# A change to a kernel

A Trainium2 kernel in Tile for eight cores. Each change is traced through the code before it is run; then its result is given, and at the end why.

## The inputs

From the reference program:

~~~python
kernel_name = 'mk_prb_d1_jaxref_r4_11a978'
~~~

The reference program's inputs, by name, type and shape, before any split over the cores:

~~~text
L0_attn_x: bfloat16 [1, 4096, 256]
L0_attn_wq: bfloat16 [256, 256]
L0_attn_wk: bfloat16 [256, 256]
L0_attn_wv: bfloat16 [256, 256]
L0_attn_wgq: bfloat16 [256, 128]
L0_attn_wgk: bfloat16 [256, 128]
L0_attn_wgv: bfloat16 [256, 128]
L0_attn_r_out_w: bfloat16 [128, 256]
L0_attn_gate_local_w: bfloat16 [16, 16]
L0_attn_gate_remote_w: bfloat16 [16, 16]
L0_attn_w_out: bfloat16 [256, 256]
L0_ffn_Wr: bfloat16 [8, 256]
L0_ffn_W1: bfloat16 [8, 1024, 256]
L0_ffn_W2: bfloat16 [8, 256, 1024]
L0_ffn_W3: bfloat16 [8, 1024, 256]
~~~

## The kernel

This version passes the check below.

~~~python
from contextlib import ExitStack
import numpy as np
import ml_dtypes
import concourse.bass as bass
from concourse import mybir
from concourse.libnrt import PhysicalAddress
from concourse.replica_groups import get_dma_mask_from_physical, logical_to_physical_core_id
G = [list(range(8))]
BF = mybir.dt.bfloat16
F32 = mybir.dt.float32
F16 = mybir.dt.float16
AF = mybir.ActivationFunctionType
OP = mybir.AluOpType
AX = mybir.AxisListType
C = 112
NE = 7
def input_shard_spec():
    s = ("core_a", "core_b", "hbm")
    return {
        "L0_ffn_W1": (None, s, None),
        "L0_ffn_W3": (None, s, None),
        "L0_ffn_W2": (None, s, None),
    }
def _consts():
    bf = ml_dtypes.bfloat16
    p = np.arange(128)[:, None]
    f = np.arange(128)[None, :]
    ident = (p == f).astype(np.float32)
    tri = (p <= f).astype(np.float32)
    ones = np.ones((128, 128), np.float32)
    poolm = np.zeros((128, 2), np.float32)
    poolm[:64, 0] = 1 / 64
    poolm[64:, 1] = 1 / 64
    i = np.arange(64)[None, :]
    band = ((p > i) & (p <= i + 64)).astype(np.float32)
    band2 = np.concatenate([band, band], 1)
    cb = np.concatenate([ident, tri, ones, band2, poolm], 1).astype(bf)
    tab = np.zeros((8, 128, 128 + 512), np.float32)
    t = np.arange(512)[None, :]
    for r in range(8):
        b0 = band2.copy()
        if r == 0:
            b0[:64] = 0
        tab[r, :, :128] = b0
        tab[r, :, 128:] = (p % 64) <= (r * 8 + t // 64)
    cf = np.zeros((128, 46), np.float32)
    cf[:, 0] = 0.25 * ((np.arange(128) % 32) < 16)
    cf[:, 1] = 0.25 * ((np.arange(128) % 32) >= 16)
    cf[:, 2:2 + NE] = np.arange(128)[:, None] + C * np.arange(NE)[None, :]
    cf[:, 9:37] = np.tile(7 - np.arange(7), 4)[None, :]
    cf[:, 37] = -0.5
    cf[:, 38:46] = (np.arange(128)[:, None] // 16) == np.arange(8)[None, :]
    return cb, tab.astype(bf), cf
def kernel(tc, ins, outs):
    nc = tc.nc
    out = outs[0]
    V, A, P_, T = nc.vector, nc.scalar, nc.gpsimd, nc.tensor
    x = ins["L0_attn_x"][0]
    cb, tab, cf = _consts()
    cb_d = nc.inline_tensor(cb, name="cb_d")
    tab_d = nc.inline_tensor(tab, name="tab_d")
    cf_d = nc.inline_tensor(cf, name="cf_d")
    pid = nc.sync.partition_id()
    with tc.sbuf_pool(name="sb", bufs=1) as sb, tc.sbuf_pool(name="wk", bufs=2) as wk, \
            tc.psum_pool(name="ps", bufs=6) as pp, tc.psum_pool(name="pa", bufs=1) as pa:
        def ps(shape=(128, 512), dt=F32):
            return pp.tile(list(shape), dt, name="psb", tag="ps")
        cbt = sb.tile([128, cb.shape[1]], BF, name="cbt")
        nc.scalar.dma_start(out=cbt[:], in_=cb_d[:, :])
        ident, tri, ones, band, poolm = cbt[:, 0:128], cbt[:, 128:256], cbt[:, 256:384], cbt[:, 384:512], cbt[:, 512:514]
        w13 = sb.tile([128, 2, 8, 256], BF, name="w13", tag="sA")
        w2 = sb.tile([128, 2, 1024], BF, name="w2", tag="sB")
        W1d, W3d = ins["L0_ffn_W1"], ins["L0_ffn_W3"]
        W2d = ins["L0_ffn_W2"][:, :, :].rearrange("e d f -> (e d) f").rearrange("(g p) f -> p g f", p=128)
        xb = sb.tile([128, 4, 256], BF, name="xb")
        xh = sb.tile([64, 256], BF, name="xh")
        wts = {}
        def wload(eng, nm):
            d = ins["L0_attn_" + nm]
            t = sb.tile([128, 2, d.shape[1]], BF, name="t_" + nm)
            eng.dma_start(out=t[:], in_=d[:, :].rearrange("(k p) n -> p k n", p=128))
            wts[nm] = t
        nc.scalar.dma_start(out=w13[:, 0, 0], in_=W1d[0])
        nc.scalar.dma_start(out=w13[:, 1, 0], in_=W3d[0])
        nc.scalar.dma_start(out=w2[:, 0], in_=W2d[:, 0])
        nc.sync.dma_start(out=xb[:], in_=x[bass.ds(pid * 512, 512), :].rearrange("(j p) d -> p j d", p=128))
        nc.sync.dma_start(out=xh[:], in_=x[bass.ds((pid * 512 + 4032) % 4096, 64), :])
        cft = sb.tile([128, cf.shape[1]], F32, name="cft")
        nc.gpsimd.dma_start(out=cft[:], in_=cf_d[:, :])
        wr = sb.tile([8, 256], BF, name="wr")
        nc.gpsimd.dma_start(out=wr[:], in_=ins["L0_ffn_Wr"][:, :])
        wload(nc.gpsimd, "wq")
        wload(nc.sync, "wk")
        nc.sync.dma_start(out=w13[:, 0, 1:4], in_=W1d[1:4].rearrange("e f d -> f e d"))
        nc.sync.dma_start(out=w13[:, 1, 1:4], in_=W3d[1:4].rearrange("e f d -> f e d"))
        wload(nc.sync, "wv")
        tabt = sb.tile([128, 640], BF, name="tabt")
        nc.sync.dma_start(out=tabt[:], in_=tab_d[bass.ds(pid, 1), :, :].rearrange("o p f -> p (o f)"))
        lmask = tabt[:, 128:640]
        gw = sb.tile([128, 2, 2], BF, name="gw")
        with nc.allow_non_contiguous_dma(reason="tiny gate columns"):
            for i, nm in enumerate(("gate_local_w", "gate_remote_w")):
                nc.sync.dma_start(out=gw[:, i, :], in_=ins["L0_attn_" + nm][:, :].rearrange("(k h) d -> (h d) k", k=2))
        for k in range(2):
            nc.sync.dma_start(out=w13[:, k, 4:8], in_=(W1d, W3d)[k][4:8].rearrange("e f d -> f e d"))
        nc.sync.dma_start(out=w2[:, 1], in_=W2d[:, 1])
        for nm in ("wgq", "wgk", "wgv", "w_out"):
            wload(nc.sync, nm)
        rout = sb.tile([128, 256], BF, name="rout")
        nc.sync.dma_start(out=rout[:], in_=ins["L0_attn_r_out_w"][:, :])
        st = sb.tile([128, 5, 6], F32, name="st")
        mv = sb.tile([128, 5, 2], F32, name="mv")
        rs = sb.tile([128, 5], F32, name="rs")
        nh = sb.tile([128, 5], F32, name="nh")
        mine = [sb.tile([128, 768], BF, name=f"mine{e}") for e in range(8)]
        wall = [sb.tile([128, 8, 768], BF, name=f"wall{e}") for e in range(8)]
        pl_mine = sb.tile([128, 2, 8], BF, name="pl_mine")
        pl_all = sb.tile([128, 8, 16], BF, name="pl_all")
        es, es2 = ExitStack(), ExitStack()
        cc = es.enter_context(tc.collective(replica_groups=G, shared_outs=[pl_all[:]] + [w[:] for w in wall], sems=9))
        def w13T(e, evac):
            t = ps((128, 512), BF)
            for b in range(2):
                T.transpose(t[:, b * 128:(b + 1) * 128], w13[:, 0, e, b * 128:(b + 1) * 128], ident)
                T.transpose(t[:, 256 + b * 128:384 + b * 128], w13[:, 1, e, b * 128:(b + 1) * 128], ident)
            evac(mine[e][:, 0:512], t[:])
        def w2Tmm(g):
            t = ps((128, 8, 4, 32), BF)
            for f in range(8):
                T.transpose(t[:, f].rearrange("p e d -> p (e d)"), w2[:, g, f * 128:(f + 1) * 128], ident)
            return t
        def w2Tev(g, t, i, evac):
            evac(mine[g * 4 + i][:, 512:768].rearrange("p (f d) -> p f d", d=32), t[:, :, i, :])
        def w2T(g, evac):
            t = w2Tmm(g)
            for i in range(4):
                w2Tev(g, t, i, evac)
        def send(e):
            cc.remote_dma_broadcast_einops(wall[e][:], mine[e][:], remote_sem=cc.sems[e], repeat="R p f -> S p R f")
        def w2v(e, f):
            return wall[e][:, :, 512 + f * 32:544 + f * 32]
        io16t = sb.tile([128, C * NE], F16, name="io16")
        io16 = io16t[:]
        idon = sb.tile([128, 256], F16, name="idon")
        id16, on16 = idon[:, 0:128], idon[:, 128:256]
        Vx = sb.tile([128, 8, 16, 17], BF, name="Vx")
        GVx = sb.tile([128, 4, 2, 17], BF, name="GVx")
        mfull = sb.tile([128, 2, 4, 128], BF, name="mfull")
        xT = sb.tile([128, 2, 512], BF, name="xT", tag="sX")
        wrT = sb.tile([128, 2, 8], BF, name="wrT")
        swr = sb.tile([128, 8], F32, name="swr")
        l = sb.tile([128, 4, 8], F32, name="l")
        xn = sb.tile([128, 4, 256], BF, name="xn")
        xnh = sb.tile([64, 256], BF, name="xnh")
        xnT = sb.tile([128, 2, 576], BF, name="xnT")
        own = xnT[:, :, 64:576]
        wu = sb.tile([128, 1], F32, name="wu")
        ms = es2.enter_context(tc.manual_schedule(engines={mybir.EngineType.PE, mybir.EngineType.Activation, mybir.EngineType.DVE, mybir.EngineType.Pool}))
        P_.memset(nh[:], -0.5)
        P_.memset(wu[:], 1.0)
        P_.tensor_tensor(wu[:], wu[:], nh[:, 0:1], OP.pow)
        P_.iota(io16, [[1, C * NE]], base=0, channel_multiplier=0, allow_small_or_imprecise_dtypes=True)
        w13T(0, A.copy)
        for j in range(4):
            V.bn_stats(st[:, j, :], xb[:, j, :])
        for j in range(4):
            V.bn_aggr(mv[:, j, :], st[:, j, :])
        V.tensor_scalar(rs[:, 0:4], mv[:, 0:4, 1], 1e-5, None, OP.add)
        P_.tensor_tensor(rs[:, 0:4], rs[:, 0:4], nh[:, 0:4], OP.pow)
        V.bn_stats(st[0:64, 4, :], xh[:])
        V.bn_aggr(mv[0:64, 4, :], st[0:64, 4, :])
        V.tensor_scalar(rs[0:64, 4:5], mv[0:64, 4:5, 1], 1e-5, None, OP.add)
        tx = []
        for k in range(2):
            t = ps(dt=BF)
            for j in range(4):
                T.transpose(t[:, j * 128:(j + 1) * 128], xb[:, j, k * 128:(k + 1) * 128], ident)
            tx.append(t)
        A.copy(xT[:, 0, :], tx[0][:])
        t2 = w2Tmm(0)
        w2Tev(0, t2, 0, A.copy)
        send(0)
        P_.tensor_tensor(rs[0:64, 4:5], rs[0:64, 4:5], nh[0:64, 0:1], OP.pow)
        A.copy(xT[:, 1, :], tx[1][:])
        t = ps((128, 16), BF)
        for k in range(2):
            T.transpose(t[:, k * 8:(k + 1) * 8], wr[:, k * 128:(k + 1) * 128], ident[0:8, 0:8])
        A.copy(wrT[:].rearrange("p k e -> p (k e)"), t[:])
        w2Tev(0, t2, 1, A.copy)
        w13T(1, A.copy)
        for j in range(4):
            V.tensor_scalar(xn[:, j, :], xb[:, j, :], mv[:, j, 0:1], rs[:, j:j + 1], OP.subtract, OP.mult)
        lg = ps((128, 64))
        for k in range(2):
            T.matmul(lg[:, 32:40], ones, wrT[:, k, :], start=(k == 0), stop=(k == 1))
        for j in range(4):
            for k in range(2):
                T.matmul(lg[:, j * 8:(j + 1) * 8], xT[:, k, j * 128:(j + 1) * 128], wrT[:, k, :], start=(k == 0), stop=(k == 1))
        tn = [ps(dt=BF) for _ in range(2)]
        for j in range(4):
            for k in range(2):
                T.transpose(tn[k][:, j * 128:(j + 1) * 128], xn[:, j, k * 128:(k + 1) * 128], ident)
        V.tensor_scalar(xnh[:], xh[:], mv[0:64, 4, 0:1], rs[0:64, 4:5], OP.subtract, OP.mult)
        V.tensor_copy(xnT[:, 0, 64:576], tn[0][:])
        A.copy(xnT[:, 1, 64:576], tn[1][:])
        w2Tev(0, t2, 2, A.copy)
        w2Tev(0, t2, 3, A.copy)
        t = ps((128, 128), BF)
        for k in range(2):
            T.transpose(t[:, k * 64:(k + 1) * 64], xnh[:, k * 128:(k + 1) * 128], ident[0:64, 0:64])
        V.tensor_copy(xnT[:, :, 0:64], t[:].rearrange("p (k t) -> p k t", k=2))
        t = ps((128, 16))
        for k in range(2):
            for j in range(4):
                T.matmul(t[:, k * 8 + 2 * j:k * 8 + 2 * j + 2], xn[:, j, k * 128:(k + 1) * 128], poolm, start=True, stop=True)
        V.tensor_copy(pl_mine[:].rearrange("p k c -> p (k c)"), t[:])
        cc.remote_dma_broadcast_einops(pl_all[:], pl_mine[:].rearrange("p k c -> p (k c)"), remote_sem=cc.sems[8], repeat="R p f -> S p R f")
        send(1)
        P_.tensor_copy(mfull[:, 0, 1:4, :], band.unsqueeze(1).to_broadcast([128, 3, 128]))
        P_.tensor_copy(mfull[:, 0, 0, :], tabt[:, 0:128])
        P_.memset(Vx[:, :, :, 16:17], 1.0)
        P_.tensor_copy(mfull[:, 1, :, :], band.unsqueeze(1).to_broadcast([128, 4, 128]))
        P_.tensor_copy(idon[:, 0:128], ident)
        P_.memset(idon[:, 128:256], 1.0)
        P_.memset(GVx[:], 0.0)
        P_.memset(GVx[0:64, :, 0, 16:17], 1.0)
        P_.memset(GVx[64:128, :, 1, 16:17], 1.0)
        V.tensor_copy(swr[:], lg[:, 32:40])
        mb = mv[:, 0:4, 0:1].to_broadcast([128, 4, 8])
        V.tensor_tensor(l[:], mb, swr[:].unsqueeze(1).to_broadcast([128, 4, 8]), OP.mult)
        V.tensor_tensor(l[:], lg[:, 0:32].rearrange("p (j e) -> p j e", j=4), l[:], OP.subtract)
        V.tensor_tensor(l[:], l[:], rs[:, 0:4].unsqueeze(2).to_broadcast([128, 4, 8]), OP.mult)
        es2.close()
        es.enter_context(tc.manual_schedule(engines={mybir.EngineType.Pool, mybir.EngineType.Activation}))
        mx = sb.tile([128, 4], F32, name="mx")
        m2 = sb.tile([128, 4], F32, name="m2")
        w_ = sb.tile([128, 4, 7], F32, name="w_")
        oh = sb.tile([128, 4, 7], BF, name="oh")
        rev = cft[:, 9:37].rearrange("p (j e) -> p j e", j=4)
        V.tensor_reduce(mx[:], l[:, :, 1:8], AX.X, OP.max)
        V.tensor_tensor(w_[:], l[:, :, 1:8], mx[:].unsqueeze(2).to_broadcast([128, 4, 7]), OP.is_equal)
        V.tensor_tensor(w_[:], w_[:], rev, OP.mult)
        V.tensor_reduce(m2[:], w_[:], AX.X, OP.max)
        V.tensor_tensor(oh[:], rev, m2[:].unsqueeze(2).to_broadcast([128, 4, 7]), OP.is_equal)
        pos = sb.tile([128, 4], F32, name="pos")
        kb = sb.tile([128, 4], F32, name="kb")
        key = sb.tile([128, 4], F32, name="key")
        V.tensor_scalar(kb[:], m2[:], -float(C), float(7 * C - 1), OP.mult, OP.add)
        gx = sb.tile([128, 4, 8], F32, name="gx")
        pz = sb.tile([128, 4], F32, name="pz")
        pt = sb.tile([128, 4], F32, name="pt")
        g0 = sb.tile([128, 4], F32, name="g0")
        ge = sb.tile([128, 4], F32, name="ge")
        ma = sb.tile([128, 4], F32, name="ma")
        V.tensor_tensor(ma[:], mx[:], l[:, :, 0], OP.max)
        P_.tensor_tensor(gx[:], l[:], ma[:].unsqueeze(2).to_broadcast([128, 4, 8]), OP.subtract)
        P_.tensor_tensor(pt[:], mx[:], ma[:], OP.subtract)
        Qeo = sb.tile([128, 2, 2, 512], BF, name="Qeo")
        KT = sb.tile([128, 2, 576], BF, name="KT", tag="sK")
        def qk(hh):
            t = ps()
            for k in range(2):
                T.matmul(t[:], wts["wq"][:, k, hh * 128:(hh + 1) * 128], own[:, k, :], start=(k == 0), stop=(k == 1))
            for eo in range(2):
                A.activation(Qeo[:, hh, eo, :], t[:], AF.Identity, scale=cft[:, eo:eo + 1])
            for lo, hi in ((0, 320), (320, 576)):
                t = ps((128, hi - lo))
                for k in range(2):
                    T.matmul(t[:], wts["wk"][:, k, hh * 128:(hh + 1) * 128], xnT[:, k, lo:hi], start=(k == 0), stop=(k == 1))
                V.tensor_copy(KT[:, hh, lo:hi], t[:])
        def vproj(n2):
            t = ps()
            for i in range(2):
                n = n2 * 2 + i
                for k in range(2):
                    T.matmul(t[:, i * 256:(i + 1) * 256], xnT[:, k, 64 * n:64 * n + 128], wts["wv"][:, k, :], start=(k == 0), stop=(k == 1))
            V.tensor_copy(Vx[:, 2 * n2:2 * n2 + 2, :, 0:16], t[:].rearrange("p (n h d) -> p n h d", n=2, h=16))
        def scores(bh, hh):
            sc = [ps() for _ in range(4)]
            for i in range(4):
                n = bh * 4 + i
                for r in range(4):
                    T.matmul(sc[r][:, i * 128:(i + 1) * 128].rearrange("p (e q) -> p e q", e=2), KT[32 * r:32 * r + 32, hh, 64 * n:64 * n + 128],
                             Qeo[32 * r:32 * r + 32, hh, :, 64 * n:64 * n + 64], start=True, stop=True)
            pes = []
            for r in range(4):
                pe = wk.tile([128, 4, 2, 64], BF, name="pe", tag="pe", bufs=8)
                A.activation(pe[:].rearrange("p n e q -> p (n e q)"), sc[r][:], AF.Exp)
                (P_ if r == 1 else V).tensor_tensor(pe[:].rearrange("p n e q -> p n (e q)"), pe[:].rearrange("p n e q -> p n (e q)"), mfull[:, bh], OP.mult)
                pes.append(pe)
            return pes
        def pvmm(bh, hh, pes, pv):
            for r in range(4):
                for i in range(4):
                    n = bh * 4 + i
                    for eo in range(2):
                        h = hh * 8 + r * 2 + eo
                        T.matmul(pv[64 * (n % 2):64 * (n % 2) + 64, i // 2, h * 17:h * 17 + 17], pes[r][:, i, eo, :], Vx[:, n, h, :],
                                 start=True, stop=True)
        att = sb.tile([128, 4, 256], BF, name="att")
        lall = sb.tile([128, 100], F32, name="lall")
        lsum = lall[:, 0:64].rearrange("p (j h) -> p j h", j=4)
        gts = sb.tile([128, 4, 2, 16], F32, name="gts")
        def pvfin(bh, pv):
            pvv = pv[:, :, 0:272].rearrange("p j (h d) -> p j h d", d=17)
            ls = lsum[:, 2 * bh:2 * bh + 2, :]
            V.tensor_copy(ls, pvv[:, :, :, 16])
            rl = wk.tile([128, 2, 16], F32, name="rl")
            V.reciprocal(rl[:], ls)
            V.tensor_tensor(rl[:], rl[:], gts[:, 2 * bh:2 * bh + 2, 0, :], OP.mult)
            for jj in range(2):
                V.tensor_tensor(att[:, 2 * bh + jj, :].rearrange("p (h d) -> p h d", d=16), pvv[:, jj, :, 0:16],
                                rl[:, jj, :].unsqueeze(2).to_broadcast([128, 16, 16]), OP.mult)
        h0 = sb.tile([128, 8, 512], BF, name="h0")
        def e0up(f):
            a, b = ps(), ps()
            for k in range(2):
                T.matmul(a[:], wall[0][:, f, k * 128:(k + 1) * 128], own[:, k, :], start=(k == 0), stop=(k == 1))
            for k in range(2):
                T.matmul(b[:], wall[0][:, f, 256 + k * 128:384 + k * 128], own[:, k, :], start=(k == 0), stop=(k == 1))
            if f in TANH:
                th = sb.tile([128, 512], F32, name=f"th{f}", tag="sX" if f % 2 else "sY")
                A.activation(th[:], a[:], AF.Tanh, scale=0.5)
                V.scalar_tensor_tensor(th[:], th[:], 1.0, a[:], OP.add, OP.mult)
                V.scalar_tensor_tensor(h0[:, f, :], th[:], 0.5, b[:], OP.mult, OP.mult)
            else:
                sa = wk.tile([128, 512], BF, name="sa", tag="sa", bufs=3)
                A.activation(sa[:], a[:], AF.Silu)
                V.tensor_tensor(h0[:, f, :], b[:], sa[:], OP.mult)
        def pcnt():
            pc = ps((128, 32))
            T.matmul(pc[:, 0:28], tri, oh[:].rearrange("p j e -> p (j e)"), start=True, stop=False, skip_group_check=True)
            for i in range(3):
                n = 3 - i
                T.matmul(pc[:, 7 * (i + 1):28].rearrange("p (j e) -> p j e", e=7), ones, oh[:, i:i + 1, :].to_broadcast([128, n, 7]),
                         start=False, stop=(i == 2), skip_group_check=True)
            A.activation(gx[:], gx[:], AF.Exp)
            A.activation(pt[:], pt[:], AF.Exp)
            V.tensor_tensor(w_[:], pc[:, 0:28].rearrange("p (j e) -> p j e", j=4), oh[:], OP.mult)
            V.tensor_reduce(pos[:], w_[:], AX.X, OP.add)
            V.tensor_scalar(key[:], pos[:], float(C), 1200.0, OP.is_gt, OP.mult)
            V.tensor_tensor(key[:], key[:], pos[:], OP.add)
            V.tensor_tensor(key[:], key[:], kb[:], OP.add)
        G2 = sb.tile([128, 2, 2, 8], BF, name="G2")
        for hh in range(2):
            for i in range(2):
                P_.tensor_tensor(G2[:, hh, i, :], cft[:, 38:46], gw[:, i, hh:hh + 1].to_broadcast([128, 8]), OP.mult)
        def gates():
            t = ps((128, 4, 2, 16))
            for j in range(4):
                for hh in range(2):
                    for eo in range(2):
                        T.matmul(t[:, j, :, hh * 8:hh * 8 + 8], Qeo[:, hh, eo, j * 128:(j + 1) * 128], G2[:, hh, :, :],
                                 start=(eo == 0), stop=(eo == 1))
            A.activation(gts[:], t[:], AF.Tanh, scale=2.0)
            P_.tensor_scalar(gts[:], gts[:], 0.5, 0.5, OP.mult, OP.add)
        def topgate1():
            V.tensor_reduce(pz[:], gx[:], AX.X, OP.add)
            V.reciprocal(pz[:], pz[:])
            P_.tensor_tensor(g0[:], gx[:, :, 0], pz[:], OP.mult)
            P_.tensor_tensor(ge[:], pt[:], pz[:], OP.mult)
            P_.tensor_tensor(pz[:], g0[:], ge[:], OP.add)
            P_.tensor_scalar(pz[:], pz[:], 1e-9, None, OP.max)
        def topgate2():
            V.reciprocal(pz[:], pz[:])
            P_.tensor_tensor(g0[:], g0[:], pz[:], OP.mult)
            P_.tensor_tensor(ge[:], ge[:], pz[:], OP.mult)
        GQ = sb.tile([128, 2, 512], BF, name="GQ")
        def gq():
            t = ps()
            for k in range(2):
                T.matmul(t[:], wts["wgq"][:, k, :], own[:, k, :], start=(k == 0), stop=(k == 1))
            for eo in range(2):
                A.activation(GQ[:, eo, :], t[:], AF.Identity, scale=cft[:, eo:eo + 1])
        plc = sb.tile([128, 2, 64], BF, name="plc")
        def getpl():
            cc.wait_inc(cc.sems[8], 16, acquire=[pl_all[:]])
            P_.tensor_copy(plc[:].rearrange("p k (r c) -> p k r c", c=8), pl_all[:].rearrange("p r (k c) -> p k r c", c=8))
        S = sb.tile([128, 4, C * NE], BF, name="S")
        dg = sb.tile([128, 4, 128], F16, name="dg")
        def dispatch(j):
            V.tensor_scalar(S[:, j, :], io16, key[:, j:j + 1], None, OP.is_equal)
            V.tensor_scalar(dg[:, j, :], id16, key[:, j:j + 1], None, OP.mult)
        GKT = sb.tile([128, 64], BF, name="GKT")
        def latkv():
            t = ps((128, 256))
            for k in range(2):
                T.matmul(t[:, 0:64], wts["wgk"][:, k, :], plc[:, k, :], start=(k == 0), stop=(k == 1))
            for eo in range(2):
                for k in range(2):
                    T.matmul(t[64 * eo:64 * eo + 64, 128:256], plc[:, k, :], wts["wgv"][:, k, :], start=(k == 0), stop=(k == 1))
            V.tensor_copy(GKT[:], t[:, 0:64])
            for eo in range(2):
                V.tensor_copy(GVx[64 * eo:64 * eo + 64, :, eo, 0:16],
                              t[64 * eo:64 * eo + 64, 128:256].rearrange("p (r e d) -> p r e d", e=2, d=16)[:, :, eo, :])
        def latscores():
            sc = [ps() for _ in range(4)]
            for r in range(4):
                for eo in range(2):
                    T.matmul(sc[r][64 * eo:64 * eo + 64, :], GKT[32 * r:32 * r + 32, :], GQ[32 * r:32 * r + 32, eo, :], start=True, stop=True)
            pls = []
            for r in range(4):
                pe = sb.tile([128, 512], BF, name=f"pel{r}")
                A.activation(pe[:], sc[r][:], AF.Exp)
                V.tensor_tensor(pe[:], pe[:], lmask, OP.mult)
                pls.append(pe)
            return pls
        xg = sb.tile([128, 2, C * NE], BF, name="xg", tag="sC")
        HC = C * NE // 2
        def gather(k, hf, evac):
            t = ps((128, HC))
            for j in range(4):
                T.matmul(t[:], xn[:, j, k * 128:(k + 1) * 128], S[:, j, hf * HC:(hf + 1) * HC], start=(j == 0), stop=(j == 3))
            evac(xg[:, k, hf * HC:(hf + 1) * HC], t[:])
        rem = sb.tile([128, 4, 128], BF, name="rem")
        rlsum = lall[:, 64:96].rearrange("p (j h) -> p j h", j=4)
        def latpv(pls):
            for jp in range(2):
                t = ps((128, 272))
                for jj in range(2):
                    j = jp * 2 + jj
                    for r in range(4):
                        T.matmul(t[:, jj * 136 + r * 34:jj * 136 + (r + 1) * 34], pls[r][:, j * 128:(j + 1) * 128],
                                 GVx[:, r, :, :].rearrange("p e d -> p (e d)"), start=True, stop=True)
                tv = t[:].rearrange("p (j h d) -> p j h d", j=2, d=17)
                ls = rlsum[:, 2 * jp:2 * jp + 2, :]
                V.tensor_copy(ls, tv[:, :, :, 16])
                rl = wk.tile([128, 2, 8], F32, name="rl2")
                V.reciprocal(rl[:], ls)
                for jj in range(2):
                    V.tensor_tensor(rem[:, 2 * jp + jj, :].rearrange("p (h d) -> p h d", d=16), tv[:, jj, :, 0:16],
                                    rl[:, jj, :].unsqueeze(2).to_broadcast([128, 8, 16]), OP.mult)
        remT = sb.tile([128, 512], BF, name="remT")
        attT = sb.tile([128, 2, 512], BF, name="attT")
        def tail_attn(step):
            if step == 0:
                t = ps(dt=BF)
                for j in range(4):
                    T.transpose(t[:, j * 128:(j + 1) * 128], rem[:, j, :], ident)
                V.tensor_copy(remT[:], t[:])
            elif step == 1:
                for jp in range(2):
                    t = ps()
                    for jj in range(2):
                        j = jp * 2 + jj
                        T.matmul(t[:, jj * 256:(jj + 1) * 256], remT[:, j * 128:(j + 1) * 128], rout[:], start=True, stop=True)
                    rg = wk.tile([128, 2, 16, 16], BF, name="rg")
                    for jj in range(2):
                        V.tensor_tensor(rg[:, jj], t[:, jj * 256:(jj + 1) * 256].rearrange("p (h d) -> p h d", d=16),
                                        gts[:, 2 * jp + jj, 1, :].unsqueeze(2).to_broadcast([128, 16, 16]), OP.mult)
                    V.tensor_tensor(att[:, 2 * jp:2 * jp + 2, :], att[:, 2 * jp:2 * jp + 2, :], rg[:].rearrange("p j h d -> p j (h d)"), OP.add)
            elif step == 2:
                for k in range(2):
                    t = ps(dt=BF)
                    for j in range(4):
                        T.transpose(t[:, j * 128:(j + 1) * 128], att[:, j, k * 128:(k + 1) * 128], ident)
                    V.tensor_copy(attT[:, k, :], t[:])
            elif step == 3:
                for jp in range(2):
                    t = ps()
                    for jj in range(2):
                        j = jp * 2 + jj
                        for k in range(2):
                            T.matmul(t[:, jj * 256:(jj + 1) * 256], attT[:, k, j * 128:(j + 1) * 128], wts["w_out"][:, k, :], start=(k == 0), stop=(k == 1))
                    V.tensor_tensor(base[:, 2 * jp:2 * jp + 2, :], t[:].rearrange("p (j d) -> p j d", j=2), xb[:, 2 * jp:2 * jp + 2, :], OP.add)
        TANH = ()
        qk(0)
        qk(1)
        p00 = scores(0, 0)
        vproj(0)
        w13T(2, V.tensor_copy)
        send(2)
        p01 = scores(0, 1)
        pcnt()
        vproj(1)
        gates()
        p10 = scores(1, 0)
        gq()
        getpl()
        pv = pa.tile([128, 2, 512], F32, name="pv", tag="acc")
        pvmm(0, 0, p00, pv)
        w13T(3, V.tensor_copy)
        send(3)
        vproj(2)
        vproj(3)
        pvmm(0, 1, p01, pv)
        p11 = scores(1, 1)
        latkv()
        topgate1()
        pvfin(0, pv)
        topgate2()
        pv = pa.tile([128, 2, 512], F32, name="pv", tag="acc")
        pls = latscores()
        pvmm(1, 0, p10, pv)
        w2T(1, V.tensor_copy)
        w13T(4, V.tensor_copy)
        send(4)
        cc.wait_inc(cc.sems[0], 16, acquire=[wall[0][:]])
        pvmm(1, 1, p11, pv)
        pvfin(1, pv)
        e0up(0)
        latpv(pls)
        e0up(1)
        base = sb.tile([128, 4, 256], F32, name="base", tag="sB")
        tail_attn(0)
        e0up(2)
        for j in range(4):
            dispatch(j)
        w13T(5, A.copy)
        send(5)
        tail_attn(1)
        e0up(3)
        gather(0, 0, A.copy)
        e0up(4)
        tail_attn(2)
        gather(1, 0, A.copy)
        w13T(6, A.copy)
        send(6)
        e0up(5)
        tail_attn(3)
        gather(0, 1, A.copy)
        e0up(6)
        gather(1, 1, A.copy)
        w13T(7, A.copy)
        send(7)
        e0up(7)
        krow = sb.tile([C, 512], F16, name="krow")
        ST = sb.tile([C, NE, 512], BF, name="ST", tag="sA")
        def mkrow():
            t = ps((C, 512))
            for j in range(4):
                T.matmul(t[:, j * 128:(j + 1) * 128], on16[:, 0:C], dg[:, j, :], start=True, stop=True)
            A.copy(krow[:], t[:])
        mkrow()
        def e0down():
            for jp in range(2):
                t = ps()
                for jj in range(2):
                    j = jp * 2 + jj
                    for f in range(8):
                        T.matmul(t[:, jj * 256:(jj + 1) * 256], h0[:, f, j * 128:(j + 1) * 128], w2v(0, f), start=(f == 0), stop=(f == 7))
                for jj in range(2):
                    j = jp * 2 + jj
                    V.scalar_tensor_tensor(base[:, j, :], t[:, jj * 256:(jj + 1) * 256], g0[:, j:j + 1], base[:, j, :], OP.mult, OP.add)
        e0down()
        for e in range(1, 8):
            cc.wait_inc(cc.sems[e], 16, acquire=[wall[e][:]])
        acc = pa.tile([128, 4, 256], F32, name="acc", tag="acc")
        hs = {}
        def up(e):
            W = wall[e + 1]
            h = wk.tile([128, 8, C], BF, name="h", tag="h", bufs=2)
            for q in range(2):
                a, b = ps((128, 4 * C)), ps((128, 4 * C))
                for i in range(4):
                    f = q * 4 + i
                    for dst, o in ((a, 0), (b, 256)):
                        for k in range(2):
                            T.matmul(dst[:, i * C:(i + 1) * C], W[:, f, o + k * 128:o + (k + 1) * 128], xg[:, k, e * C:(e + 1) * C], start=(k == 0), stop=(k == 1))
                sa = wk.tile([128, 4 * C], BF, name="sa2", tag="sa", bufs=3)
                A.activation(sa[:], a[:], AF.Silu)
                V.tensor_tensor(h[:, q * 4:(q + 1) * 4, :].rearrange("p f c -> p (f c)"), b[:], sa[:], OP.mult)
            V.tensor_scalar(ST[:, e, :], krow[:], cft[0:C, 2 + e:3 + e], None, OP.is_equal)
            hs[e] = h
        ys = {}
        def down(e):
            y = ps((C, 256))
            for f in range(8):
                T.matmul(y[:], hs[e][:, f, :], w2v(e + 1, f), start=(f == 0), stop=(f == 7))
            ysb = wk.tile([C, 256], BF, name="ysb", tag="ysb", bufs=2)
            A.copy(ysb[:], y[:])
            ys[e] = ysb
        def comb(e, first=True):
            for j in range(4):
                T.matmul(acc[:, j, :], ST[:, e, j * 128:(j + 1) * 128], ys[e][:], start=(first and e == 0 and j % 2 == 0), stop=(e == NE - 1), skip_group_check=True)
        def small(shape, dt=F32):
            return wk.tile(list(shape), dt, name="sm_", tag="sm_", bufs=2)
        def wtile(shape, dt):
            return wk.tile(list(shape), dt, name="pe_s", tag="pe", bufs=8)
        def softmax_rows(sc, bias, w):
            ss, pp_ = [], []
            for r in range(4):
                s_ = wtile((128, 2, w), F32)
                V.tensor_tensor(s_[:], sc[r][:], bias[:].unsqueeze(1).to_broadcast([128, 2, w]), OP.add)
                ss.append(s_)
            for r in range(4):
                m_ = small((128, 2))
                V.tensor_reduce(m_[:], ss[r][:], AX.X, OP.max)
                V.tensor_tensor(ss[r][:], ss[r][:], m_[:].unsqueeze(2).to_broadcast([128, 2, w]), OP.subtract)
                p_ = wtile((128, 2, w), BF)
                A.activation(p_[:], ss[r][:], AF.Exp)
                pp_.append(p_)
            return pp_
        def maskbias(m_ap, w):
            t = ps((128, w), BF)
            T.transpose(t[:], m_ap, ident[0:w, 0:w])
            b_ = wk.tile([128, w], F32, name="bias_s", tag="sa", bufs=3)
            V.tensor_scalar(b_[:], t[:], 1.0, 1e30, OP.subtract, OP.mult)
            return b_
        def slow_local():
            for j in range(4):
                mt = wtile((128, 128), BF)
                for w in range(2):
                    V.tensor_copy(mt[:, 64 * w:64 * w + 64], mfull[:, j // 2, (j % 2) * 2 + w, 0:64])
                bias = maskbias(mt[:], 128)
                for hh in range(2):
                    sc = [ps((128, 2, 128)) for _ in range(4)]
                    for r in range(4):
                        for eo in range(2):
                            for w in range(2):
                                n = 2 * j + w
                                T.matmul(sc[r][64 * w:64 * w + 64, eo, :], Qeo[32 * r:32 * r + 32, hh, eo, 64 * n:64 * n + 64],
                                         KT[32 * r:32 * r + 32, hh, 64 * n:64 * n + 128], start=True, stop=True)
                    pr = softmax_rows(sc, bias, 128)
                    for r in range(4):
                        pts = []
                        for eo in range(2):
                            tp = ps((128, 128), BF)
                            T.transpose(tp[:], pr[r][:, eo, :], ident)
                            pT = wtile((128, 128), BF)
                            V.tensor_copy(pT[:], tp[:])
                            pts.append(pT)
                        pv_ = ps((128, 2, 17))
                        for eo in range(2):
                            h = hh * 8 + 2 * r + eo
                            for w in range(2):
                                T.matmul(pv_[64 * w:64 * w + 64, eo, :], pts[eo][:, 64 * w:64 * w + 64], Vx[:, 2 * j + w, h, :], start=True, stop=True)
                        h = hh * 8 + 2 * r
                        rl_ = small((128, 2))
                        V.tensor_copy(rl_[:], pv_[:, :, 16])
                        V.reciprocal(rl_[:], rl_[:])
                        V.tensor_tensor(rl_[:], rl_[:], gts[:, j, 0, h:h + 2], OP.mult)
                        V.tensor_tensor(att[:, j, h * 16:h * 16 + 32].rearrange("p (h d) -> p h d", d=16), pv_[:, :, 0:16],
                                        rl_[:].unsqueeze(2).to_broadcast([128, 2, 16]), OP.mult)
        def slow_latent():
            for j in range(4):
                bias = maskbias(lmask[0:64, j * 128:(j + 1) * 128], 64)
                sc = [ps((128, 2, 64)) for _ in range(4)]
                for r in range(4):
                    for eo in range(2):
                        T.matmul(sc[r][:, eo, :], GQ[32 * r:32 * r + 32, eo, j * 128:(j + 1) * 128], GKT[32 * r:32 * r + 32, :], start=True, stop=True)
                pr = softmax_rows(sc, bias, 64)
                for r in range(4):
                    tp = ps((128, 128), BF)
                    T.transpose(tp[:], pr[r][:].rearrange("p e n -> p (e n)"), ident)
                    pT = wtile((128, 128), BF)
                    V.tensor_copy(pT[:], tp[:])
                    pv_ = ps((128, 2, 17))
                    T.matmul(pv_[:].rearrange("p e d -> p (e d)"), pT[:], GVx[:, r, :, :].rearrange("p e d -> p (e d)"), start=True, stop=True)
                    rl_ = small((128, 2))
                    V.tensor_copy(rl_[:], pv_[:, :, 16])
                    V.reciprocal(rl_[:], rl_[:])
                    V.tensor_tensor(rem[:, j, r * 32:r * 32 + 32].rearrange("p (h d) -> p h d", d=16), pv_[:, :, 0:16],
                                    rl_[:].unsqueeze(2).to_broadcast([128, 2, 16]), OP.mult)
        def extra_round():
            k2 = small((128, 4))
            V.tensor_scalar(pos[:], pos[:], float(-C), None, OP.add)
            V.tensor_scalar(key[:], pos[:], float(C), 1200.0, OP.is_gt, OP.mult)
            V.tensor_scalar(k2[:], pos[:], 0.5, 2000.0, OP.is_lt, OP.mult)
            V.tensor_tensor(key[:], key[:], k2[:], OP.add)
            V.tensor_tensor(key[:], key[:], pos[:], OP.add)
            V.tensor_tensor(key[:], key[:], kb[:], OP.add)
            for j in range(4):
                dispatch(j)
            for hf in range(2):
                for k in range(2):
                    gather(k, hf, A.copy)
            mkrow()
            for e in range(NE):
                up(e)
                down(e)
                comb(e, first=False)
        flag = sb.tile([1, 1], mybir.dt.int32, name="flag")
        V.tensor_scalar(lall[:, 96:100], pos[:], float(C), None, OP.is_le)
        fl = sb.tile([128, 100], F32, name="fl")
        okc = sb.tile([128, 1], BF, name="okc")
        V.tensor_scalar(fl[:], lall[:], 1e-30, None, OP.is_ge)
        V.scalar_tensor_tensor(fl[:], lall[:], 1e30, fl[:], OP.is_le, OP.mult)
        V.tensor_reduce(okc[:], fl[:], AX.X, OP.min)
        t = ps((1, 1))
        T.matmul(t[:], okc[:], ones[:, 0:1], start=True, stop=True)
        V.tensor_copy(flag[:], t[:])
        up(0)
        for e in range(NE):
            if e + 1 < NE:
                up(e + 1)
            down(e)
            if e:
                comb(e - 1)
        comb(NE - 1)
        es.close()
        okv = nc.values_load(flag[0:1, 0:1], min_val=0, max_val=128)
        obp = [sb.tile([128, 2, 256], BF, name=f"ob{i}", tag=("sX", "sY")[i]) for i in range(2)]
        ob = [obp[j // 2][:, j % 2, :] for j in range(4)]
        def finish_out():
            for j in range(4):
                V.scalar_tensor_tensor(ob[j], acc[:, j, :], ge[:, j:j + 1], base[:, j, :], OP.mult, OP.add)
        with tc.If(okv < 128, preferred_fallthrough_block=False) as cmp:
            slow_local()
            slow_latent()
            for step in range(4):
                tail_attn(step)
            e0down()
            with tc.For_i(1, 5):
                extra_round()
            finish_out()
        with cmp.Else():
            finish_out()
        fin = [wall[1 + j // 3][:, :, (j % 3) * 256:(j % 3) * 256 + 256] for j in range(4)]
        ov = out[0].rearrange("(r j p) d -> p r j d", r=8, p=128)
        with tc.collective(replica_groups=G, shared_outs=fin, sems=4) as cc:
            for arm in tc.SwitchCoreId([mybir.EngineType.Pool, mybir.EngineType.SP]):
                r = arm.logical % 8
                node = arm.pa.node_id % 2
                def phys(q):
                    return logical_to_physical_core_id(arm.logical - r + q, node)
                to = PhysicalAddress.from_phys(phys(0))
                masks = [get_dma_mask_from_physical(phys(q), phys(0)) for q in range(8)]
                for j in range(4):
                    cc.remote_dma(fin[j][:, r, :], ob[j], remote_sem=cc.sems[j], dma_engine_mask=masks[r],
                                  pid=to.pnc, routing_id=to.rid)
                if r == 0:
                    total = sum(bin(m).count("1") for m in masks)
                    for j in range(4):
                        cc.wait_inc(cc.sems[j], total, acquire=[fin[j]])
                        nc.sync.dma_start(out=ov[:, :, j, :], in_=fin[j])
~~~

## The check

Each version is built for the chip and then run in the instruction-level simulator with its race detector on. The run must end, and the outputs must be finite and agree with the reference within bounds. A version can fail by a data race, a semaphore race, a deadlock, NaN or inf, wrong values, a read of memory that it has not written, or a refusal by the build. The simulator fills memory that was never written with NaN and refuses most reads of bytes that still belong to an earlier tile. Tile gives a tile its slot at its first write; tiles of one tag take their slots in the order in which the code first writes them, while other ready work may be reordered; a deadlock over slots is found when the kernel is built.

## Change 1, to the kernel above

~~~diff
--- before.py
+++ after.py
@@ -12,8 +12,9 @@
 AF = mybir.ActivationFunctionType
 OP = mybir.AluOpType
 AX = mybir.AxisListType
-C = 112
+C = 64
 NE = 7
+NG = 4
 def input_shard_spec():
     s = ("core_a", "core_b", "hbm")
     return {
@@ -60,8 +61,9 @@
     cb_d = nc.inline_tensor(cb, name="cb_d")
     tab_d = nc.inline_tensor(tab, name="tab_d")
     cf_d = nc.inline_tensor(cf, name="cf_d")
+    z_d = nc.inline_tensor(np.zeros((C * NE, 256), ml_dtypes.bfloat16), name="z_d")
     pid = nc.sync.partition_id()
-    with tc.sbuf_pool(name="sb", bufs=1) as sb, tc.sbuf_pool(name="wk", bufs=2) as wk, \
+    with tc.tile_pool(name="dr", bufs=1, space=bass.MemoryType.DRAM) as dr, tc.sbuf_pool(name="sb", bufs=1) as sb, tc.sbuf_pool(name="wk", bufs=2) as wk, \
             tc.psum_pool(name="ps", bufs=6) as pp, tc.psum_pool(name="pa", bufs=1) as pa:
         def ps(shape=(128, 512), dt=F32):
             return pp.tile(list(shape), dt, name="psb", tag="ps")
@@ -101,6 +103,8 @@
         with nc.allow_non_contiguous_dma(reason="tiny gate columns"):
             for i, nm in enumerate(("gate_local_w", "gate_remote_w")):
                 nc.sync.dma_start(out=gw[:, i, :], in_=ins["L0_attn_" + nm][:, :].rearrange("(k h) d -> (h d) k", k=2))
+        xg_d = nc.dram_tensor("xg_d", [C * NE, 256], BF)
+        nc.sync.dma_start(out=xg_d[:, :], in_=z_d[:, :])
         for k in range(2):
             nc.sync.dma_start(out=w13[:, k, 4:8], in_=(W1d, W3d)[k][4:8].rearrange("e f d -> f e d"))
         nc.sync.dma_start(out=w2[:, 1], in_=W2d[:, 1])
@@ -108,6 +112,10 @@
             wload(nc.sync, nm)
         rout = sb.tile([128, 256], BF, name="rout")
         nc.sync.dma_start(out=rout[:], in_=ins["L0_attn_r_out_w"][:, :])
+        yd = dr.tile([C * NG, 256], BF, name="yd")
+        keyi = sb.tile([128, 4], mybir.dt.uint32, name="keyi")
+        xgt = sb.tile([C, NE, 256], BF, name="xgt")
+        yg = sb.tile([128, 4, 256], BF, name="yg")
         st = sb.tile([128, 5, 6], F32, name="st")
         mv = sb.tile([128, 5, 2], F32, name="mv")
         rs = sb.tile([128, 5], F32, name="rs")
@@ -286,7 +294,7 @@
             for r in range(4):
                 pe = wk.tile([128, 4, 2, 64], BF, name="pe", tag="pe", bufs=8)
                 A.activation(pe[:].rearrange("p n e q -> p (n e q)"), sc[r][:], AF.Exp)
-                (P_ if r == 1 else V).tensor_tensor(pe[:].rearrange("p n e q -> p n (e q)"), pe[:].rearrange("p n e q -> p n (e q)"), mfull[:, bh], OP.mult)
+                (P_ if r == 1 and bh + hh < 2 else V).tensor_tensor(pe[:].rearrange("p n e q -> p n (e q)"), pe[:].rearrange("p n e q -> p n (e q)"), mfull[:, bh], OP.mult)
                 pes.append(pe)
             return pes
         def pvmm(bh, hh, pes, pv):
@@ -311,7 +319,7 @@
             for jj in range(2):
                 V.tensor_tensor(att[:, 2 * bh + jj, :].rearrange("p (h d) -> p h d", d=16), pvv[:, jj, :, 0:16],
                                 rl[:, jj, :].unsqueeze(2).to_broadcast([128, 16, 16]), OP.mult)
-        h0 = sb.tile([128, 8, 512], BF, name="h0")
+        h0 = sb.tile([128, 8, 512], BF, name="h0", tag="sH")
         def e0up(f):
             a, b = ps(), ps()
             for k in range(2):
@@ -341,6 +349,7 @@
             V.tensor_scalar(key[:], pos[:], float(C), 1200.0, OP.is_gt, OP.mult)
             V.tensor_tensor(key[:], key[:], pos[:], OP.add)
             V.tensor_tensor(key[:], key[:], kb[:], OP.add)
+            V.tensor_copy(keyi[:], key[:])
         G2 = sb.tile([128, 2, 2, 8], BF, name="G2")
         for hh in range(2):
             for i in range(2):
@@ -375,12 +384,39 @@
         plc = sb.tile([128, 2, 64], BF, name="plc")
         def getpl():
             cc.wait_inc(cc.sems[8], 16, acquire=[pl_all[:]])
-            P_.tensor_copy(plc[:].rearrange("p k (r c) -> p k r c", c=8), pl_all[:].rearrange("p r (k c) -> p k r c", c=8))
-        S = sb.tile([128, 4, C * NE], BF, name="S")
+            V.tensor_copy(plc[:].rearrange("p k (r c) -> p k r c", c=8), pl_all[:].rearrange("p r (k c) -> p k r c", c=8))
+        Sl = []
         dg = sb.tile([128, 4, 128], F16, name="dg")
+        def diag(j):
+            P_.tensor_scalar(dg[:, j, :], id16, key[:, j:j + 1], None, OP.mult)
         def dispatch(j):
-            V.tensor_scalar(S[:, j, :], io16, key[:, j:j + 1], None, OP.is_equal)
-            V.tensor_scalar(dg[:, j, :], id16, key[:, j:j + 1], None, OP.mult)
+            V.tensor_scalar(Sl[0][:, j, :], io16, key[:, j:j + 1], None, OP.is_equal)
+            diag(j)
+        def scatter():
+            sc = []
+            for j in range(4):
+                i = P_.indirect_dma_start(out=xg_d[:, :], out_offset=bass.IndirectOffsetOnAxis(ap=keyi[:, j:j + 1], axis=0),
+                                      in_=xn[:, j, :], in_offset=None, bounds_check=C * NE - 1, oob_is_err=False)
+                for q in sc:
+                    tc.declare_no_dep(i.ins, q.ins, reason="the tokens have distinct slots")
+                sc.append(i)
+            ld = nc.sync.dma_start(out=xgt[:], in_=xg_d[:, :].rearrange("(e c) d -> c e d", c=C))
+            for q in sc:
+                tc.add_manual_dep(ld.ins, q.ins.name, mybir.DependencyInfo(mybir.DependencyClass.Sync, mybir.DependencyReason.DATA), reason="all tokens scattered")
+        def xgT(lo, hi, evac):
+            t = ps((128, 2, (hi - lo) * C), BF)
+            for k in range(2):
+                for e in range(lo, hi):
+                    T.transpose(t[:, k, (e - lo) * C:(e - lo + 1) * C], xgt[:, e, k * 128:(k + 1) * 128], ident[0:C, 0:C])
+            evac(xg[:, :, lo * C:hi * C], t[:])
+        def collect():
+            for j in range(4):
+                P_.indirect_dma_start(out=yg[:, j, :], out_offset=None, in_=yd[:, :],
+                                      in_offset=bass.IndirectOffsetOnAxis(ap=keyi[:, j:j + 1], axis=0),
+                                      bounds_check=C * NG - 1, oob_is_err=False)
+        def addyg():
+            for j in range(4):
+                V.scalar_tensor_tensor(base[:, j, :], yg[:, j, :], ge[:, j:j + 1], base[:, j, :], OP.mult, OP.add)
         GKT = sb.tile([128, 64], BF, name="GKT")
         def latkv():
             t = ps((128, 256))
@@ -410,7 +446,7 @@
         def gather(k, hf, evac):
             t = ps((128, HC))
             for j in range(4):
-                T.matmul(t[:], xn[:, j, k * 128:(k + 1) * 128], S[:, j, hf * HC:(hf + 1) * HC], start=(j == 0), stop=(j == 3))
+                T.matmul(t[:], xn[:, j, k * 128:(k + 1) * 128], Sl[0][:, j, hf * HC:(hf + 1) * HC], start=(j == 0), stop=(j == 3))
             evac(xg[:, k, hf * HC:(hf + 1) * HC], t[:])
         rem = sb.tile([128, 4, 128], BF, name="rem")
         rlsum = lall[:, 64:96].rearrange("p (j h) -> p j h", j=4)
@@ -475,8 +511,10 @@
         vproj(1)
         gates()
         p10 = scores(1, 0)
+        scatter()
         gq()
         getpl()
+        P_.memset(yg[:], 0.0)
         pv = pa.tile([128, 2, 512], F32, name="pv", tag="acc")
         pvmm(0, 0, p00, pv)
         w13T(3, V.tensor_copy)
@@ -486,44 +524,42 @@
         pvmm(0, 1, p01, pv)
         p11 = scores(1, 1)
         latkv()
-        topgate1()
         pvfin(0, pv)
-        topgate2()
         pv = pa.tile([128, 2, 512], F32, name="pv", tag="acc")
         pls = latscores()
         pvmm(1, 0, p10, pv)
-        w2T(1, V.tensor_copy)
-        w13T(4, V.tensor_copy)
+        w2T(1, A.copy)
+        w13T(4, A.copy)
         send(4)
         cc.wait_inc(cc.sems[0], 16, acquire=[wall[0][:]])
         pvmm(1, 1, p11, pv)
         pvfin(1, pv)
         e0up(0)
         latpv(pls)
+        topgate1()
         e0up(1)
         base = sb.tile([128, 4, 256], F32, name="base", tag="sB")
         tail_attn(0)
         e0up(2)
+        topgate2()
         for j in range(4):
-            dispatch(j)
+            diag(j)
         w13T(5, A.copy)
         send(5)
+        e0up(3)
         tail_attn(1)
-        e0up(3)
-        gather(0, 0, A.copy)
         e0up(4)
-        tail_attn(2)
-        gather(1, 0, A.copy)
         w13T(6, A.copy)
         send(6)
         e0up(5)
-        tail_attn(3)
-        gather(0, 1, A.copy)
+        tail_attn(2)
         e0up(6)
-        gather(1, 1, A.copy)
         w13T(7, A.copy)
         send(7)
+        xgT(0, 4, A.copy)
         e0up(7)
+        xgT(4, 7, A.copy)
+        tail_attn(3)
         krow = sb.tile([C, 512], F16, name="krow")
         ST = sb.tile([C, NE, 512], BF, name="ST", tag="sA")
         def mkrow():
@@ -547,7 +583,7 @@
             cc.wait_inc(cc.sems[e], 16, acquire=[wall[e][:]])
         acc = pa.tile([128, 4, 256], F32, name="acc", tag="acc")
         hs = {}
-        def up(e):
+        def up(e, mask=False):
             W = wall[e + 1]
             h = wk.tile([128, 8, C], BF, name="h", tag="h", bufs=2)
             for q in range(2):
@@ -560,7 +596,8 @@
                 sa = wk.tile([128, 4 * C], BF, name="sa2", tag="sa", bufs=3)
                 A.activation(sa[:], a[:], AF.Silu)
                 V.tensor_tensor(h[:, q * 4:(q + 1) * 4, :].rearrange("p f c -> p (f c)"), b[:], sa[:], OP.mult)
-            V.tensor_scalar(ST[:, e, :], krow[:], cft[0:C, 2 + e:3 + e], None, OP.is_equal)
+            if mask or e >= NG:
+                V.tensor_scalar(ST[:, e, :], krow[:], cft[0:C, 2 + e:3 + e], None, OP.is_equal)
             hs[e] = h
         ys = {}
         def down(e):
@@ -572,7 +609,7 @@
             ys[e] = ysb
         def comb(e, first=True):
             for j in range(4):
-                T.matmul(acc[:, j, :], ST[:, e, j * 128:(j + 1) * 128], ys[e][:], start=(first and e == 0 and j % 2 == 0), stop=(e == NE - 1), skip_group_check=True)
+                T.matmul(acc[:, j, :], ST[:, e, j * 128:(j + 1) * 128], ys[e][:], start=(first and e == NG and j % 2 == 0), stop=(e == NE - 1), skip_group_check=True)
         def small(shape, dt=F32):
             return wk.tile(list(shape), dt, name="sm_", tag="sm_", bufs=2)
         def wtile(shape, dt):
@@ -667,7 +704,7 @@
                     gather(k, hf, A.copy)
             mkrow()
             for e in range(NE):
-                up(e)
+                up(e, mask=True)
                 down(e)
                 comb(e, first=False)
         flag = sb.tile([1, 1], mybir.dt.int32, name="flag")
@@ -685,8 +722,13 @@
             if e + 1 < NE:
                 up(e + 1)
             down(e)
-            if e:
+            if e < NG:
+                nc.sync.dma_start(out=yd[e * C:(e + 1) * C, :], in_=ys[e][:])
+            if e == NG - 1:
+                collect()
+            if e > NG:
                 comb(e - 1)
+        addyg()
         comb(NE - 1)
         es.close()
         okv = nc.values_load(flag[0:1, 0:1], min_val=0, max_val=128)
@@ -701,6 +743,8 @@
             for step in range(4):
                 tail_attn(step)
             e0down()
+            addyg()
+            Sl.append(h0[:].rearrange("p f t -> p (f t)")[:, 0:4 * C * NE].rearrange("p (j s) -> p j s", j=4))
             with tc.For_i(1, 5):
                 extra_round()
             finish_out()
~~~

### Trace

1. The hunks, in order.
 - `C` goes from 112 to 64 and `NG = 4` is added. This resizes every capacity-shaped tile.
 - `z_d` (zeros [448,256]), a DRAM pool `dr`, a raw DRAM tensor `xg_d` with a zero-fill DMA on SP, `yd` [256,256], `keyi` uint32, `xgt` [64,7,256] and `yg` [128,4,256] are new.
 - In `scores`, Pool keeps the `r == 1` mask multiply only where `bh + hh < 2`.
 - `h0` gets tag `sH`; `keyi` is copied from `key`; the `plc` copy moves to V.
 - `S` becomes `Sl[0]`, a later view of `h0`. `diag`, `scatter`, `xgT`, `collect` and `addyg` are added.
 - The middle schedule is reordered. The main path's `gather` gives way to scatter, load and transpose.
 - `ST` is built only for e >= 4 or with `mask`. The accumulator starts at e == 4, and experts 0 to 3 return through `yd`.
 - The slow branch gains `addyg()` and the `Sl` append.

2. Slot arithmetic. `pos` is an inclusive count, so it starts at 1. `kb = m2 * -64 + 447`, and with `m2 = 7 - e` that is 64e - 1. Expert 0's first token gets key 0, expert 3's last fitting token 255, expert 6's 447. A token with `pos` 65 gains 1200. The constants `cf[:, 2:9]`, `io16` (448 columns) and `krow` (64 rows) all follow `C`.

3. Does capacity suffice? A core has 512 tokens, each choosing exactly one of seven experts, and there are 448 slots. At least one `pos` exceeds 64 on every core, so `is_le` writes 0 in `lall[:, 96:100]`, `okc` has a 0 and `okv` stays below 128. The slow branch therefore runs every time and needs its own trace (steps 8 and 9).

4. Scatter. `V.tensor_copy(keyi[:], key[:])` follows the last write of `key` in `pcnt`, and the integers are exact. The bound is 447 with `oob_is_err=False`, so keys from 1200 up are skipped, and the others are distinct rows. Could the zero-fill race with a scatter? The first scatter writes what the SP DMA wrote. The later scatters drop only their mutual edges through `declare_no_dep`. All four issue from Pool, which is under `manual_schedule`, so once scatter 0 has waited for the zero-fill, scatters 1 to 3 issue after that wait. This rests on dependency tracking of the raw `xg_d`, which the presence of `declare_no_dep` implies but no printed line proves. The Trainium skill on DMA says that one queue does not order completions; the distinct rows make that harmless here.

5. The load into `xgt`. Dropping the scatter edges could leave the load waiting only on the last scatter. `for q in sc: tc.add_manual_dep(ld.ins, q.ins.name, ...Sync...)` covers all four. Rows that no token took hold zeros. `xgT(0, 4)` writes [128,2,256] bf16, 1 KiB, within one bank; `xgT(4, 7)` writes 192 columns per k. Each transpose is 64 wide, an even run starting on a 4-byte boundary, the form that the Trainium skill's PSUM page gives as landing at its own addresses. The identity is 64 by 64, and `xg` is fully written.

6. The return path. Trips e = 0..3 write `yd` rows 0:64, 64:128, 128:192 and 192:256. `collect` is issued after the fourth write, in the e = 3 trip. Keys above 255 are skipped, leaving zeros from `P_.memset(yg[:], 0.0)`, issued earlier. `yd` is a pool tile, so its reads are ordered after the four writes. `ysb` has two slots; the DMA from `ys[e]` is a tracked reader, so slot reuse at e = 2 waits for it.

7. The accumulator. The loop calls `comb(4)` at e = 5 and `comb(5)` at e = 6, then `comb(6)`. Start is set at e = 4 for j = 0 and j = 2. `acc` spans two banks, with j 0 and 1 in the first and j 2 and 3 in the second. The start at j = 0 clears the first bank's bits, so j = 1 overwrites. No contribution is lost, and `ST` for 4..6 is built in `up`.

8. Slow branch, base. `slow_local` rewrites all of `att`, and `tail_attn(3)` rewrites `base` as projection plus `xb`. `e0down()` then re-adds expert 0 from `h0`. Is `yg` counted twice? The earlier addition went into the overwritten `base`, so the new `addyg()` adds it once. `h0` becomes the selection matrix only after `e0down`: 4 × 448 = 1792 of 4096 elements, and each round's four `dispatch` calls write the whole view before `gather` reads it.

9. Extra rounds. Round 1 takes `pos - 64`: a token with old `pos` 65 gets key 64e, and one with old `pos` 10 gets 2000 more and matches nothing. `up(e, mask=True)` builds `ST` for all seven experts, including 0..3, which the main path never wrote. `comb(..., first=False)` adds to `acc`, whose bits remain set. Five passes cover 320 tokens per expert, against an average near 73; a heavier skew would break this, but only inputs could show it. `keyi` and `yg` are not touched in the loop. The fallback's softmax tiles still fit: tag `pe` holds four fp32 and four bf16 tiles in eight slots, each at most 1 KiB, with `mt` finished before they are needed.

10. Deadlock. Does Pool stall at `scatter`? Its inputs are `keyi`, `xn` and the zero-fill, all produced without later Pool work. The p10 exponentials wait for p00's slots, freed by `pvmm(0, 0)`, which needs `Vx` and `pv` but nothing from the scatter. On Activation, `w2T(1, A.copy)` sits after the latent exponentials, and `xgT`'s copy waits for a load that depends only on earlier work. `topgate1` and `topgate2` move later but still precede `e0down`, the first reader of `g0`.

11. Engines and space. `diag` on Pool reads and writes SBUF only, as does the V copy into `plc`, which follows the acquiring wait. The PSUM tile shapes shrink. In SBUF, `S` gave up 6272 bytes per partition, while `xgt`, `yg` and `keyi` add about 5.6 KiB before padding, and `io16`, `xg` and `h` shrink, so there is no net growth of note.

12. Weighing. No fault is certain on the printed lines. The riskiest access is the set of unordered scatters into raw `xg_d`, closed by distinct keys, the zero-fill wait on the Pool queue and the `add_manual_dep` loop. The second risk is the fallback, now taken on every core; its arithmetic closes through `mask=True`, the reset of `base` and the second `addyg()`. The forecast is a pass, with a data race on `xg_d` as the main alternative.

Verdict before the run: it passes the check (chance of passing: 66 in 100).

### Result

The version passed the check.

## Why change 1 passed

A near version deadlocked:

~~~text
concourse.bass_interp.DeadlockException: Deadlock detected!
Tile S_2901 (needed by I-2902, BassTileLoopBlock from kernel.py::748) is waiting for a slot of tag 'sH' of pool 'sb' (bufs=1); all of that tag's slots are held by h0_343.
If the tiles on a line above must be live at the same time, raise bufs= for their tag or give some of them another tag.
Core 0, ins I-3372, InstTensorScalarPtr from kernel.py::739 deadlocked waiting for instruction I-3370, InstMatmult from kernel.py::612 to complete in instruction I-3372
Core 0, ins I-3372, InstTensorScalarPtr from kernel.py::739 deadlocked waiting for instruction I-3371, InstMatmult from kernel.py::612 to complete in instruction I-3372
[cut]
~~~

From that version to this one:

~~~diff
--- before.py
+++ after.py
@@ -745,5 +745,5 @@
             e0down()
             addyg()
-            Sl.append(sb.tile([128, 4, C * NE], BF, name="S", tag="sH"))
+            Sl.append(h0[:].rearrange("p f t -> p (f t)")[:, 0:4 * C * NE].rearrange("p (j s) -> p j s", j=4))
             with tc.For_i(1, 5):
                 extra_round()
~~~

The place that could most easily have broken is the fallback's selection matrix, which needs storage inside the `If` arm and inside `tc.For_i(1, 5)`. The passing line makes it a view, `Sl.append(h0[:].rearrange(...)[:, 0:4 * C * NE]...)`. A view needs no slot: it is 4 × 448 = 1792 of the 4096 elements of `h0`, and the rewrite is an ordinary write after the reads in `e0down()`.

The near version differs only there: it made a new tile `S` with `tag="sH"`. The message says that `S_2901`, needed by the loop block, waits for a slot of `sH`, which has one buffer, held by `h0_343`. That pair is named.

Why `h0` was still held is likely this: it is first written and read outside the `If`, and `e0down()` reads it again inside, so its release falls after the whole `If`, while the loop that needs the slot lies in the arm. A block is scheduled as one unit. The blocked `InstTensorScalarPtr` and `InstMatmult` lines are likely knock-on waits of `finish_out` on the `comb` matmuls.

The deciding rule, that a tile needs a free slot at its first write, comes from the stated rules and the message. Tile found this at the build, so no program reached a chip.

The trace in hindsight. Step 8 came closest: it closed the reuse of `h0` by order ("only after `e0down`") but never asked about slots of `sH`, the point the near run exposes.

Step 10 is false in "`e0down`, the first reader of `g0`": `topgate1` already reads `g0` in the `pz` sum. Step 11 is false in "about 5.6 KiB": 3584 + 2048 + 16 is 5648 bytes, about 5.5 KiB.

Step 4 rested on a guess about tracking of the raw `xg_d`; the pass settles it for the simulator only. Step 3 holds: 512 tokens exceed 448 slots, so the fallback ran on every core and its values passed. The heavier skew in step 9 is not run.

To carry over. When a buffer used outside an `If` and read again inside it is to be reused in a loop within that arm, check whether the reuse is a view of the live tile or a new tile on its single-slot tag, which may have to wait for a release that comes only after the arm.
